# A change to a kernel

A Trainium2 kernel in raw Bass. Each change is traced through the code before it is run; then its result is given, and at the end why.

## The inputs

From the reference program:

~~~python
kernel_name = 'mk_decoder_preln_d2_seqx_r4_d52c7d'
~~~

The reference program's inputs, by name, type and shape:

~~~text
x: float32 [2, 1024, 256]
ctx_1024: float32 [2, 64, 256]
L0_attn_Wq: float32 [256, 1024]
L0_attn_Wkv: float32 [256, 2048]
L0_attn_Wo: float32 [1024, 256]
L0_attn_bo: float32 [256]
L0_attn_rel_emb: float32 [32, 16]
L0_xattn_Wq: float32 [256, 512]
L0_xattn_Wk: float32 [256, 512]
L0_xattn_Wv: float32 [256, 512]
L0_xattn_Wo: float32 [512, 256]
L0_xattn_bo: float32 [256]
L0_ffn_norm_weight: float32 [256]
L0_ffn_gate_weight: bfloat16 [8, 256]
L0_ffn_gate_bias: bfloat16 [8]
L0_ffn_mlp1_weight: bfloat16 [8, 512, 256]
L0_ffn_mlp1_bias: bfloat16 [8, 512]
L0_ffn_mlp2_weight: bfloat16 [8, 256, 256]
L0_ffn_mlp2_bias: bfloat16 [8, 256]
L1_attn_la_wqs: float32 [16, 256, 64]
L1_attn_la_wks: float32 [16, 256, 64]
L1_attn_la_wvs: float32 [16, 256, 64]
L1_attn_la_pw: float32 [1024, 256]
L1_attn_la_pb: float32 [256]
L1_attn_la_g: float32 [256]
L1_attn_la_b: float32 [256]
L1_attn_lf_w1: float32 [256, 1024]
L1_attn_lf_b1: float32 [1024]
L1_attn_lf_w2: float32 [1024, 256]
L1_attn_lf_b2: float32 [256]
L1_attn_lf_g: float32 [256]
L1_attn_lf_b: float32 [256]
L1_attn_sa_wqs: float32 [16, 256, 64]
L1_attn_sa_wks: float32 [16, 256, 64]
L1_attn_sa_wvs: float32 [16, 256, 64]
L1_attn_sa_pw: float32 [1024, 256]
L1_attn_sa_pb: float32 [256]
L1_attn_sa_g: float32 [256]
L1_attn_sa_b: float32 [256]
L1_attn_pf_w1: float32 [256, 1024]
L1_attn_pf_b1: float32 [1024]
L1_attn_pf_w2: float32 [1024, 256]
L1_attn_pf_b2: float32 [256]
L1_attn_pf_g: float32 [256]
L1_attn_pf_b: float32 [256]
L1_xattn_W_qa: float32 [8, 256, 256]
L1_xattn_b_qa: float32 [8, 256]
L1_xattn_W_ka: float32 [8, 256, 256]
L1_xattn_b_ka: float32 [8, 256]
L1_xattn_W_va: float32 [8, 256, 256]
L1_xattn_b_va: float32 [8, 256]
L1_xattn_W_qt: float32 [8, 256, 256]
L1_xattn_b_qt: float32 [8, 256]
L1_xattn_W_kt: float32 [8, 256, 256]
L1_xattn_b_kt: float32 [8, 256]
L1_xattn_W_vt: float32 [8, 256, 256]
L1_xattn_b_vt: float32 [8, 256]
L1_xattn_W_o: float32 [8, 256, 256]
L1_xattn_b_o: float32 [8, 256]
L1_xattn_W_ffn: float32 [8, 256, 256]
L1_xattn_b_ffn: float32 [8, 256]
L1_xattn_gamma: float32 [8, 256]
L1_xattn_beta: float32 [8, 256]
L1_xattn_gating_factor: float32 [8]
L1_ffn_Wg: float32 [256, 8]
L1_ffn_A: float32 [8, 256, 16]
L1_ffn_B: float32 [8, 16, 256]
~~~

## The kernel

This version passes the check below. Parts that the changes do not touch are left out, as marked.

~~~python
import math
from contextlib import ExitStack, contextmanager
import numpy as np
import concourse.bass as bass
from concourse import mybir
F32 = mybir.dt.float32
F32R = mybir.dt.float32r
BF16 = mybir.dt.bfloat16
ALU = mybir.AluOpType
ACT = mybir.ActivationFunctionType
AX = mybir.AxisListType
P = 128
D = 256
KC = D // P
B, T = 2, 1024
N = B * T
CH = 512
NT = CH // P
NCH = N // CH
EPS = 1e-5
H0, DH = 16, 64
HP = H0 // 2
NKEY = 64
XH, WIN = 8, 4
# ... lines 25 to 27 left out
SEG = 32
FF = 1024
EH, EHD = 8, 32
# ... lines 31 to 34 left out
class Signals:
    def __init__(self, nc, ctx, phase):
        self.nc, self.ctx, self.phase, self.made = nc, ctx, phase, {}
    def __call__(self, name):
        if name not in self.made:
            self.made[name] = self.ctx.enter_context(self.nc.semaphore(f"{self.phase}_{name}"))
# ... lines 41 to 47 left out
        self.sig, self.banks, self.units = sig, banks, units
        self.at = {u: i for i, u in enumerate(units)}
# ... lines 50 to 73 left out
def norm_stats(v, sig, ln, x, st, mv, tiles):
    for t in range(tiles):
        v.bn_stats(st[:, t, :], x[:, t, :]).then_inc(sig(f"{ln}_stats"), 1)
    for t in range(tiles):
        v.wait_ge(sig(f"{ln}_stats"), t + 1)
        v.bn_aggr(mv[:, t, :], st[:, t, :]).then_inc(sig(f"{ln}_var"), 1)
def norm_rstd(g, sig, ln, mv, rs, mhalf, tiles):
    g.wait_ge(sig(f"{ln}_var"), tiles)
    g.tensor_scalar(rs[:, 0:tiles], mv[:, 0:tiles, 1], EPS, None, ALU.add).then_inc(sig(f"{ln}_eps"), 1)
    g.wait_ge(sig(f"{ln}_eps"), 1)
    g.tensor_tensor(rs[:, 0:tiles], rs[:, 0:tiles], mhalf[:, 0:tiles], ALU.pow).then_inc(sig(f"{ln}_rstd"), 1)
def norm_apply(v, sig, ln, x, out, mv, rs, tiles):
    v.wait_ge(sig(f"{ln}_rstd"), 1)
    for t in range(tiles):
        v.tensor_scalar(out[:, t, :], x[:, t, :], mv[:, t, 0:1], rs[:, t:t + 1],
                        ALU.subtract, ALU.mult).then_inc(sig(f"{ln}_h"), 1)
# ... lines 90 to 92 left out
        bank = banks.take(pe, f"{stage}", k)
# ... lines 94 to 96 left out
def columns_act(a, sig, banks, stage, cols):
    for k in range(KC):
        a.wait_ge(sig(f"{stage}_ps"), k + 1)
        a.activation(cols[:, k, :], banks(stage, k), ACT.Copy).then_inc(sig(f"{stage}_out"), 1)
def rows_pe(pe, sig, banks, stage, cols, weight, pieces, width=D):
    for u in range(NT // 2):
        bank = banks.take(pe, stage, u)
# ... lines 104 to 109 left out
def top_two(v, sig, name, chain, logits, rev, w, combine):
# ... lines 111 to 131 left out
    v.tensor_tensor(combine[:, :, :], one[:, :, :], two[:, :, :], ALU.add).then_inc(sig(f"{name}_combine"), 1)
# ... lines 133 to 140 left out
def setup(nc, A, S, K, psum):
    with ExitStack() as ctx:
        sig = Signals(nc, ctx, "s")
        def sb(name, shape, dt=F32):
            return ctx.enter_context(nc.sbuf_tensor(f"s_{name}", shape, dt))
# ... lines 146 to 153 left out
        be, wev, bev = sb("be", [P, 4, KC]), sb("wev", [P, 2, KC, D]), sb("bev", [P, D])
# ... lines 155 to 159 left out
        with nc.Block() as block:
            @block.sync
            def _(sp):
                for dst, src in ((emb[:, :], A["rel_emb"]), (hot[:, :], A["hot"])):
                    sp.dma_start(dst, src).then_inc(sig("ld_table"), 16)
                for dst, src in ((ctxT[:, :, :], A["ctxT"]), (pe_[:, :, :], A["posT"]),
                                 (wk[:, :, :], A["b_wk"]), (wv[:, :, :], A["b_wv"])):
                    sp.dma_start(dst, src).then_inc(sig("ld_b"), 16)
                for dst, src in ((we[:, :, :, :], A["e_wk"]), (be[:, :, :], A["e_bk"]), (wev[:, :, :, :], A["e_wv"]),
                                 (bev[:, :], A["e_bv"]), (cs[:, :, :], A["e_kcs"]), (gate[:, :], A["e_gate"])):
                    sp.dma_start(dst, src).then_inc(sig("ld_e"), 16)
                sp.wait_ge(sig("table_out"), 4)
                sp.dma_start(S["table"][:, :], table[:, :]).then_inc(sig("st"), 16)
                sp.wait_ge(sig("zeroed"), 3)
                for wn in range(B * WIN):
                    sp.dma_start(S["vb"][wn, :, :], zero[:, :]).then_inc(sig("st_zero"), 16)
                sp.wait_ge(sig("st_zero"), 16 * B * WIN)
                sp.wait_ge(sig("bv_out"), 1)
                for h in range(XH):
                    dst = S["vb"].rearrange("w (h k) n -> h w k n", h=XH)[h, :, :, h * DH:(h + 1) * DH]
                    sp.dma_start(dst, vrow[:, h * DH:(h + 1) * DH]).then_inc(sig("st"), 16)
                sp.wait_ge(sig("kb_out"), 2)
                sp.dma_start(S["kb"].rearrange("w p n -> p w n"),
                             kb[:, :, :, :].rearrange("p w h k -> p w (h k)")).then_inc(sig("st"), 16)
                sp.wait_ge(sig("ek_out"), 2 * 4)
                sp.dma_start(S["ek"].rearrange("b p n -> p b n"),
                             ek[:, :, :, :, :].rearrange("p b s m k -> p b (s m k)")).then_inc(sig("st"), 16)
                sp.wait_ge(sig("ev_out"), 1)
                sp.dma_start(S["ev"].rearrange("b p n -> p b n"), ev[:, :, :]).then_inc(sig("st"), 16)
                sp.wait_ge(sig("st"), 16 * (1 + XH + 3))
            @block.gpsimd
            def _(g):
                g.memset(zero[:, :], 0.0).then_inc(sig("zeroed"), 1)
                g.memset(kb[:, :, :, :], 0.0).then_inc(sig("zeroed"), 1)
                g.memset(ek[:, :, :, :, :], 0.0).then_inc(sig("zeroed"), 1)
                g.wait_ge(sig("ld_b"), 16 * 4)
                for b in range(B):
                    g.tensor_tensor(hc[:, :, b * NKEY:(b + 1) * NKEY], ctxT[:, :, b * NKEY:(b + 1) * NKEY],
                                    pe_[:, :, :], ALU.add).then_inc(sig("hc"), 1)
            @block.scalar
            def _(a):
                a.dma_start(w[:, :, :], A["a_wqkv"].rearrange("h p n -> p h n")).then_inc(sig("ld_w"), 16)
                for c in range(4):
                    a.wait_ge(sig("table_ps"), c + 1)
                    a.activation(table[:, c * 512:(c + 1) * 512], psum[0:H0, c, :], ACT.Copy).then_inc(sig("table_out"), 1)
                a.wait_ge(sig("ld_w"), 16)
                a.activation(whi[:, :, :], w[:, :, :], ACT.Copy).then_inc(sig("w_hi"), 1)
# ... lines 207 to 216 left out
                a.dma_start(S["wqkv"].rearrange("h p s n -> p s h n")[:, 0, :, :], whi[:, :, :].bitcast(F32)).then_inc(sig("st_w"), 16)
                a.dma_start(S["wqkv"].rearrange("h p s n -> p s h n")[:, 1, :, :], wlo[:, :, :].bitcast(F32)).then_inc(sig("st_w"), 16)
                a.wait_ge(sig("st_w"), 32)
            @block.tensor
            def _(pe):
# ... lines 222 to 225 left out
                pe.wait_ge(sig("hc"), B)
                for hp in range(4):
                    for k in range(KC):
                        last = pe.matmul(psum[:, 4, hp * P:(hp + 1) * P], wk[:, k, hp * P:(hp + 1) * P], hc[:, k, :],
# ... lines 230 to 244 left out
                for s in range(2):
                    for b in range(B):
# ... lines 247 to 252 left out
            def _(v):
                chain = Chain(v, sig("v_chain"))
                v.wait_ge(sig("w_hi"), 1)
                v.tensor_tensor(wlo[:, :, :], w[:, :, :], whi[:, :, :].bitcast(F32), ALU.subtract).then_inc(sig("w_lo"), 1)
# ... lines 257 to 260 left out
                chain(v.tensor_scalar(gate[:, :], gate[:, :], EHD ** -0.5, None, ALU.mult))
                for s in range(2):
                    v.wait_ge(sig("ek_ps"), s + 1)
                    for m in range(KC):
                        i = 2 * s + m
                        for sw, dst in ((0, t1), (1, t2)):
                            chain(v.scalar_tensor_tensor(dst[:, i, :], psum[:, 6 + s, (sw * KC + m) * P:(sw * KC + m + 1) * P],
                                                         be[:, 2 * s + sw, m:m + 1], cs[:, sw, :], ALU.add, ALU.mult))
                        chain(v.tensor_tensor(t1[:, i, :], t1[:, i, :], t2[:, i, :], ALU.add))
                        chain(v.tensor_scalar(t1[:, i, :], t1[:, i, :], gate[:, 0:1] if s else EHD ** -0.5, None, ALU.mult))
                    for h in range(4):
                        rows = slice(h * EHD, (h + 1) * EHD)
                        for b in range(B):
                            last = v.tensor_copy(ek[rows, b, s, :, h * NKEY:(h + 1) * NKEY],
                                                 t1[rows, 2 * s:2 * s + 2, b * NKEY:(b + 1) * NKEY])
                        last.then_inc(sig("ek_out"), 1)
                v.wait_ge(sig("ev_ps"), 1)
                v.tensor_tensor(ev[:, :, :], psum[:, 0, :].rearrange("p (b n) -> p b n", b=B),
                                over_tiles(bev[:, :], B), ALU.add).then_inc(sig("ev_out"), 1)
        sig.clear()
def self_attention(nc, A, S, K, psum):
    ident, mhalf = K["ident"], K["mhalf"]
    tiles = N // P
    with ExitStack() as ctx:
        def sb(name, shape, dt=F32):
            return ctx.enter_context(nc.sbuf_tensor(f"a_{name}", shape, dt))
        hT = [sb("hT_hi", [P, KC, N], F32R), sb("hT_lo", [P, KC, N], F32R)]
        with ExitStack() as inner:
            sig = Signals(nc, inner, "an")
            x = inner.enter_context(nc.sbuf_tensor("an_x", [P, tiles, D], F32))
            h = inner.enter_context(nc.sbuf_tensor("an_h", [P, tiles, D], F32))
            st = inner.enter_context(nc.sbuf_tensor("an_st", [P, tiles, 6], F32))
            mv = inner.enter_context(nc.sbuf_tensor("an_mv", [P, tiles, 2], F32))
            rs = inner.enter_context(nc.sbuf_tensor("an_rs", [P, tiles], F32))
            units = [(k, c) for c in range(NCH) for k in range(KC)]
            with nc.Block() as block:
                @block.sync
                def _(sp):
                    sp.dma_start(x[:, :, :], A["x_rev"].rearrange("(t p) d -> p t d", p=P)).then_inc(sig("ld"), 16)
                @block.gpsimd
                def _(g):
                    norm_rstd(g, sig, "n", mv, rs, mhalf, tiles)
                @block.tensor
                def _(pe):
                    for u, (k, c) in enumerate(units):
                        pe.wait_ge(sig("n_h"), NT * (c + 1))
                        for t in range(NT):
                            last = pe.transpose(psum[:, u, t * P:(t + 1) * P], h[:, c * NT + t, k * P:(k + 1) * P], ident[:, :])
                        last.then_inc(sig("hT_ps"), 1)
                @block.scalar
                def _(a):
                    for u, (k, c) in enumerate(units):
                        a.wait_ge(sig("hT_ps"), u + 1)
                        a.activation(hT[0][:, k, c * CH:(c + 1) * CH], psum[:, u, :], ACT.Copy).then_inc(sig("hT_hi"), 1)
                @block.vector
                def _(v):
                    v.wait_ge(sig("ld"), 16)
                    norm_stats(v, sig, "n", x, st, mv, tiles)
                    norm_apply(v, sig, "n", x, h, mv, rs, tiles)
                    for u, (k, c) in enumerate(units):
                        v.wait_ge(sig("hT_hi"), u + 1)
                        cols = slice(c * CH, (c + 1) * CH)
                        v.tensor_tensor(hT[1][:, k, cols], psum[:, u, :], hT[0][:, k, cols].bitcast(F32), ALU.subtract)
# ... lines 324 to 354 stand in the diff
                sp.dma_start(W[:, :, :, :].rearrange("p s k n -> p s (k n)").bitcast(F32),
# ... lines 356 to 377 stand in the diff
                    else:
                        for t in range(NT):
                            tile = slice(b * T + c * CH + t * P, b * T + c * CH + (t + 1) * P)
                            for i, (ws, hs, k) in enumerate(parts):
                                last = pe.matmul(bank[:, t * P:(t + 1) * P], hT[hs][:, k, tile], W[:, ws, k, 2 * P:3 * P],
# ... lines 383 to 436 stand in the diff
                            last = a.activation(Q[0:DH, hl, b, (1 - c) * CH:(2 - c) * CH],
                                                psum[hl * DH:(hl + 1) * DH, u % 8, ::-1], ACT.Copy, scale=-DH ** -0.5)
                        elif what == "k":
                            for half in range(2):
                                last = a.activation(KH[half * DH:(half + 1) * DH, hl, b, c * CH:(c + 1) * CH], rows, ACT.Copy)
# ... lines 442 to 479 stand in the diff
                            tok = slice((1 - c) * CH, (2 - c) * CH)
                            last = v.scalar_tensor_tensor(Q[DH:2 * DH, hl, b, tok], psum[hl * DH:(hl + 1) * DH, u % 8, ::-1],
                                                          -DH ** -0.5, Q[0:DH, hl, b, tok].bitcast(F32), ALU.mult, ALU.subtract)
                        elif what == "k":
                            tok = slice(c * CH, (c + 1) * CH)
# ... lines 485 to 533 stand in the diff
            queues = [pairs[i::2] for i in range(2)]
            @block.sync
            def _(sp):
                for dst, src in queues[0]:
                    sp.dma_start(dst, src).then_inc(loaded, 16)
                sp.wait_ge(loaded, 16 * len(pairs))
            @block.scalar
            def _(a):
                for dst, src in queues[1]:
                    a.dma_start(dst, src).then_inc(loaded, 16)
                a.wait_ge(loaded, 16 * len(pairs))
        nc.gpsimd.sem_clear(loaded)
        nc.all_engine_barrier()
def cross_and_mixture(nc, A, S, K, psum):
    ident, identb, mhalf, rev = K["ident"], K["identb"], K["mhalf"], K["rev"]
    with ExitStack() as ctx:
        sig = Signals(nc, ctx, "b")
        def sb(name, shape, dt=F32):
            return ctx.enter_context(nc.sbuf_tensor(f"b_{name}", shape, dt))
        wo, bwq, bwo = sb("wo", [P, HP, D]), sb("wq", [P, KC, 512]), sb("bwo", [P, 4, D])
        w1 = sb("w1", [P, KC, E0 * 2 * I0], BF16)
        w2b, w2 = sb("w2b", [P, E0, KC, D], BF16), sb("w2", [P, E0, KC, D])
        gw, gb = sb("gw", [P, KC, E0], BF16), sb("gb", [P, E0], BF16)
        b1b, b1 = sb("b1b", [P, E0, 2, KC], BF16), sb("b1", [P, E0, 2, KC])
        b2b, b2 = sb("b2b", [E0, D], BF16), sb("b2", [E0, D])
        bo_a, bo_b, nw = sb("bo_a", [P, D]), sb("bo_b", [P, D]), sb("nw", [P, D])
        load(nc, [(wo[:, :, :], A["a_wo"]), (bwq[:, :, :], A["b_wq"]), (bwo[:, :, :], A["b_wo"]),
                  (w1[:, :, :], A["m_w1"]), (w2b[:, :, :, :], A["m_w2"]), (gw[:, :, :], A["m_gw"]),
                  (gb[:, :], A["m_gb"]), (b1b[:, :, :, :], A["m_b1"]), (b2b[:, :], A["m_b2"]),
                  (bo_a[:, :], A["a_bo"]), (bo_b[:, :], A["b_bo"]), (nw[:, :], A["m_nw"])])
        with nc.Block() as block:
            @block.vector
            def _(v):
                v.tensor_copy(w2[:, :, :, :], w2b[:, :, :, :])
                v.tensor_copy(b2[:, :], b2b[:, :])
                v.tensor_copy(b1[:, :, 0, :], b1b[:, :, 0, :])
                v.tensor_scalar(b1[:, :, 1, :], b1b[:, :, 1, :], 1.0, None, ALU.add)
        oT = sb("oT", [P, HP, CH])
        x, h, x1, x2 = (sb(n, [P, NT, D]) for n in ("x", "h", "x1", "x2"))
        hT = sb("hT", [P, KC, CH])
        st, mv, rs = sb("st", [P, NT, 6]), sb("mv", [P, NT, 2]), sb("rs", [P, NT])
# ... lines 575 to 578 left out
        pT = sb("pT", [P, CH])
# ... lines 580 to 596 left out
        with nc.Fori(0, B) as b, nc.Fori(0, 2) as half, turn(nc, sig) as block:
            c = b * 2 + half
            def rows(t):
                return t[bass.ds(c * CH, CH), :].rearrange("(t p) d -> p t d", p=P)
            @block.sync
            def _(sp):
                sp.dma_start(x[:, :, :], rows(A["x"])).then_inc(sig("ld_x"), 16)
                sp.dma_start(oT[:, :, :], S["oT"][:, :, bass.ds(c * CH, CH)].rearrange("h p n -> p h n")).then_inc(sig("ld_o"), 16)
                sp.dma_start(kb[:, :, :], S["kb"][bass.ds(c * 2, 2), :, :].rearrange("w p n -> p w n")).then_inc(sig("ld_kv"), 16)
                sp.dma_start(vb[:, :, :], S["vb"][bass.ds(c * 2, 2), :, :].rearrange("w p n -> p w n")).then_inc(sig("ld_kv"), 16)
                sp.wait_ge(sig("x3"), 1)
                sp.dma_start(rows(S["x3"]), h[:, :, :]).then_inc(sig("st"), 16)
                grid = S["x3p"].rearrange("(b i h t l) d -> b h l i t d", b=B, i=SEG, h=2, t=NT)
                for l in range(4):
                    sp.dma_start(grid[bass.ds(b, 1), bass.ds(half, 1), l, :, :, :].rearrange("b h i t d -> (b h i) t d"),
                                 h[l * SEG:(l + 1) * SEG, :, :]).then_inc(sig("st"), 16)
                sp.wait_ge(sig("st"), 16 * 5)
            @block.tensor
            def _(pe):
                pe.wait_ge(sig("ld_o"), 16)
                rows_pe(pe, sig, banks, "ay", oT, wo, HP)
                columns_pe(pe, sig, banks, "bT", h, ident, "bn_h", NT)
# ... lines 619 to 627 left out
                for t in range(NT):
                    for m in range(4):
                        cols = slice(t * P + m * 2 * WK, t * P + (m + 1) * 2 * WK)
# ... lines 631 to 635 left out
                for t in range(NT):
                    last = pe.transpose(bank[:, t * P:(t + 1) * P],
                                        pr[:, t * XH:(t + 1) * XH, :].rearrange("p g k -> p (g k)"), ident[:, :])
# ... lines 639 to 661 left out
                def up(e):
                    for n in range(4):
                        m, part = n // 2, n % 2
                        bank = banks.take(pe, "m1", 4 * e + n)
                        at = e * 2 * I0 + part * I0 + m * P
# ... lines 667 to 699 left out
            def _(a):
                columns_act(a, sig, banks, "bT", hT)
                for m in range(4):
                    a.wait_ge(sig("bq_ps"), m + 1)
                    a.activation(qT[:, m, :], banks("bq", m), ACT.Copy, scale=DH ** -0.5).then_inc(sig("bq_out"), 1)
# ... lines 705 to 707 left out
                a.activation(pT[:, :], banks("bp", 0), ACT.Copy).then_inc(sig("bp_out"), 1)
                for m in range(4):
                    a.wait_ge(sig("bv_ps"), m + 1)
                    a.activation(bo[:, m, :], banks("bv", m), ACT.Copy).then_inc(sig("bv_out"), 1)
                for k in range(KC):
                    a.wait_ge(sig("mT_ps"), k + 1)
                    a.activation(nT[:, k, :], banks("mT", k).bitcast(BF16)[:, 0:CH], ACT.Copy).then_inc(sig("mT_out"), 1)
# ... lines 715 to 723 left out
                a.activation(cT[:, :], banks("mc", 0)[0:E0, :], ACT.Copy).then_inc(sig("mc_out"), 1)
# ... lines 725 to 727 left out
            def _(g):
                g.wait_ge(sig("ld_x"), 16)
                g.tensor_tensor(x[:, :, :], x[:, :, :], over_tiles(bo_a[:, :], NT), ALU.add).then_inc(sig("x_bo"), 1)
                norm_rstd(g, sig, "bn", mv, rs, mhalf, NT)
                g.wait_ge(sig("ay_out"), 2)
                g.tensor_tensor(x[:, :, :], x1[:, :, :], over_tiles(bo_b[:, :], NT), ALU.add).then_inc(sig("x1_bo"), 1)
                g.wait_ge(sig("b_inv"), 1)
                g.tensor_tensor(pr[:, :, :], pr[:, :, :], spread(mx[:, :], WK), ALU.mult).then_inc(sig("b_probs"), 1)
                norm_rstd(g, sig, "mn", mv, rs, mhalf, NT)
                g.wait_ge(sig("m_ss"), NT)
                g.tensor_scalar(ss[:, :], ss[:, :], 1.0 / D, EPS, ALU.mult, ALU.add).then_inc(sig("m_ms"), 1)
                g.wait_ge(sig("m_ms"), 1)
                g.tensor_tensor(ss[:, :], ss[:, :], mhalf[:, 0:NT], ALU.pow).then_inc(sig("m_rms"), 1)
                for j in range(2 * E0):
# ... lines 742 to 744 left out
                    g.tensor_tensor(gs[:, j % 2, :], gate[:, j % 2, :], sg[:, j % 2, :], ALU.mult).then_inc(sig("m_gs"), 1)
                g.wait_ge(sig("m_out"), 1)
                g.tensor_tensor(h[:, :, :], x2[:, :, :], mo[:, :, :], ALU.add).then_inc(sig("x3"), 1)
            @block.vector
            def _(v):
                chain = Chain(v, sig("v_chain"))
                def add_rows(stage, base, ready, out):
                    v.wait_ge(sig(ready), 1)
                    for u in range(2):
                        v.wait_ge(sig(f"{stage}_ps"), u + 1)
                        v.tensor_tensor(out[:, 2 * u:2 * u + 2, :], banks(stage, u).rearrange("p (t d) -> p t d", t=2),
                                        base[:, 2 * u:2 * u + 2, :], ALU.add).then_inc(sig(f"{stage}_out"), 1)
# ... lines 757 to 763 left out
                v.tensor_tensor(pr[:, :, :], s, spread(mx[:, :], WK), ALU.subtract).then_inc(sig("bs_out"), 1)
                v.wait_ge(sig("b_exp"), 1)
                chain(v.tensor_reduce(mx[:, :], pr[:, :, :], AX.X, ALU.add))
                v.reciprocal(mx[:, :], mx[:, :]).then_inc(sig("b_inv"), 1)
# ... lines 768 to 770 left out
                for t in range(NT):
                    v.wait_ge(sig("mn_h"), t + 1)
                    v.scalar_tensor_tensor(junk[:, t, :], xc[:, t, :], 1.0, xc[:, t, :], ALU.mult, ALU.mult,
                                           accum_out=ss[:, t:t + 1]).then_inc(sig("m_ss"), 1)
                v.wait_ge(sig("m_rms"), 1)
                for t in range(NT):
                    v.scalar_tensor_tensor(nr[:, t, :], xc[:, t, :], ss[:, t:t + 1], nw[:, :],
                                           ALU.mult, ALU.mult).then_inc(sig("m_normed"), 1)
                v.wait_ge(sig("mg_ps"), 1)
                v.tensor_tensor(lg[:, :, :], banks("mg", 0)[:, 0:NT * E0].rearrange("p (t e) -> p t e", t=NT),
                                over_tiles(gb[:, :], NT), ALU.add).then_inc(sig("mg_out"), 1)
# ... lines 782 to 784 left out
                def clipped(j):
# ... lines 786 to 789 left out
                    v.tensor_scalar(gate[:, j % 2, :], banks("m1", 2 * j), b1[:, e, 0, m:m + 1], LIMIT,
                                    ALU.add, ALU.min).then_inc(sig("m_gate"), 1)
# ... lines 792 to 794 left out
                    v.tensor_scalar(lin[:, j % 2, :], banks("m1", 2 * j + 1), b1[:, e, 1, m:m + 1], LIMIT + 1.0,
                                    ALU.add, ALU.min).then_inc(sig("m1_out"), 2)
                def activated(j):
# ... lines 798 to 802 left out
                    v.scalar_tensor_tensor(act[:, e % 2, m, :], lin[:, j % 2, :], 1.0 - LIMIT, gs[:, j % 2, :],
                                           ALU.max, ALU.mult).then_inc(sig("m_act"), 1)
# ... lines 805 to 829 left out
def group_attention(nc, A, S, K, psum, ph, normed_first):
    ident, mhalf, eye = K["ident"], K["mhalf"], K["eye"]
    src = S["x3"] if normed_first else S["a2p"]
    with ExitStack() as ctx:
        sig = Signals(nc, ctx, ph)
        def sb(name, shape, dt=F32):
            return ctx.enter_context(nc.sbuf_tensor(f"{ph}_{name}", shape, dt))
# ... lines 837 to 850 left out
        oT = sb("oT", [P, HP, CH])
        st, mv, rs = sb("st", [P, NT, 6]), sb("mv", [P, NT, 2]), sb("rs", [P, NT])
        h1 = qT
        with nc.Block() as block:
            @block.gpsimd
            def _(g):
                g.memset(blocks[:, :, :, :], 0.0)
# ... lines 858 to 863 left out
        with nc.Fori(0, B) as b, nc.Fori(0, 2) as half, turn(nc, sig) as block:
            c = b * 2 + half
            def rows(t):
                return t[bass.ds(c * CH, CH), :].rearrange("(t p) d -> p t d", p=P)
            @block.sync
            def _(sp):
                sp.dma_start(x[:, :, :] if normed_first else e[:, :, :], rows(src)).then_inc(sig("ld_x"), 16)
                if not normed_first:
                    sp.dma_start(x[:, :, :], rows(S["x3p"])).then_inc(sig("ld_res"), 16)
                sp.wait_ge(sig("result"), 1)
                if normed_first:
                    grid = S["a2p"].rearrange("(b i h t l) d -> b h l i t d", b=B, i=SEG, h=2, t=NT)
                    for l in range(4):
                        sp.dma_start(grid[bass.ds(b, 1), bass.ds(half, 1), l, :, :, :].rearrange("b h i t d -> (b h i) t d"),
                                     z[l * SEG:(l + 1) * SEG, :, :]).then_inc(sig("st"), 16)
                    sp.wait_ge(sig("st"), 16 * 4)
                else:
                    sp.dma_start(rows(S["x4p"]), z[:, :, :]).then_inc(sig("st"), 16)
                    sp.wait_ge(sig("st"), 16)
            @block.tensor
            def _(pe):
# ... lines 885 to 902 left out
                def scores(t):
                    for par in range(2):
                        bank = banks.take(pe, "ds", 2 * t + par)
                        half_rows = slice(par * DH, (par + 1) * DH)
                        for m in range(HP):
                            for s in range(P // SEG):
                                tok = slice(t * P + s * SEG, t * P + (s + 1) * SEG)
                                last = pe.matmul(bank[s * SEG:(s + 1) * SEG, m * SEG:(m + 1) * SEG],
                                                 qT[half_rows, m, tok], kT[half_rows, m, tok], start=True, stop=True)
                        last.then_inc(sig("ds_ps"), 1)
                def values(t):
                    pe.wait_ge(sig("d_blocks"), t + 1)
                    pe.wait_ge(sig("dv_out"), 2 * (t + 1))
                    for n in range(2):
                        bank = banks.take(pe, "do", 2 * t + n)
                        for i in range(4):
                            m = 4 * n + i
                            for par in range(2):
                                last = pe.matmul(bank[par * DH:(par + 1) * DH, i * P:(i + 1) * P],
                                                 val[:, t, (2 * m + par) * DH:(2 * m + par + 1) * DH],
                                                 blocks[:, t % 2, par * HP + m, :], start=True, stop=True)
                        last.then_inc(sig("do_ps"), 1)
# ... lines 925 to 941 left out
            def _(a):
# ... lines 943 to 966 left out
            def _(g):
# ... lines 968 to 997 left out
            def _(v):
# ... lines 999 to 1016 left out
                def inverse(t):
                    v.wait_ge(sig("d_exp"), t + 1)
                    chain(v.tensor_reduce(mx[:, t % 2, :], pr[:, t % 2, :, :], AX.X, ALU.add))
                    v.reciprocal(mx[:, t % 2, :], mx[:, t % 2, :]).then_inc(sig("d_inv"), 1)
                def transposed(t):
# ... lines 1022 to 1024 left out
                    for s in range(P // SEG):
                        part = slice(s * SEG, (s + 1) * SEG)
# ... lines 1027 to 1047 left out
def context_and_low_rank(nc, A, S, K, psum, out):
    ident, mhalf, rev = K["ident"], K["mhalf"], K["rev"]
    with ExitStack() as ctx:
        sig = Signals(nc, ctx, "e")
        def sb(name, shape, dt=F32):
            return ctx.enter_context(nc.sbuf_tensor(f"e_{name}", shape, dt))
# ... lines 1054 to 1068 left out
        pT = sb("pT", [P, EH, CH])
        oT = sb("oT", [P, KC, CH])
        st, mv, rs = sb("st", [P, NT, 6]), sb("mv", [P, NT, 2]), sb("rs", [P, NT])
# ... lines 1072 to 1081 left out
        with nc.Fori(0, B) as b, nc.Fori(0, 2) as half, turn(nc, sig) as block:
            c = b * 2 + half
            @block.sync
            def _(sp):
                sp.dma_start(x[:, :, :], S["x4p"][bass.ds(c * CH, CH), :].rearrange("(t p) d -> p t d", p=P)).then_inc(sig("ld_x"), 16)
                sp.dma_start(cs[:, :, :].rearrange("p s n -> p (s n)"),
                             A["e_cs"][bass.ds(half, 1), :, :].rearrange("a p n -> (a p) n")).then_inc(sig("ld_cs"), 16)
                sp.dma_start(ek[:, :, :, :].rearrange("p s m k -> p (s m k)"),
                             S["ek"][bass.ds(b, 1), :, :].rearrange("a p n -> (a p) n")).then_inc(sig("ld_kv"), 16)
                sp.dma_start(ev[:, :], S["ev"][bass.ds(b, 1), :, :].rearrange("a p n -> (a p) n")).then_inc(sig("ld_kv"), 16)
                sp.wait_ge(sig("fo_out"), 2)
                grid = out.rearrange("b (j h t l) d -> b h l j t d", j=SEG, h=2, t=NT)
                for l in range(4):
                    sp.dma_start(grid[bass.ds(b, 1), bass.ds(half, 1), l, :, :, :].rearrange("b h j t d -> (b h j) t d"),
                                 h[l * SEG:(l + 1) * SEG, :, :]).then_inc(sig("st"), 16)
                sp.wait_ge(sig("st"), 16 * 4)
            @block.tensor
            def _(pe):
# ... lines 1100 to 1110 left out
                def scores(i):
                    t, m = i // KC, i % KC
                    bank = banks.take(pe, "es", i).rearrange("p (h k) -> p h k", h=4)
                    for s in range(2):
                        last = pe.matmul(bank[:, :, s * NKEY:(s + 1) * NKEY], qT[:, s, m, t * P:(t + 1) * P],
                                         ek[:, s, m, :].rearrange("p (h k) -> p h k", h=4), start=True, stop=True)
                    last.then_inc(sig("es_ps"), 1)
# ... lines 1118 to 1154 left out
            def _(a):
# ... lines 1156 to 1161 left out
                for i in range(NU):
                    t, m = i // KC, i % KC
                    a.wait_ge(sig("es_out"), i + 1)
                    part = pr[:, t, 4 * m:4 * m + 4, :]
# ... lines 1166 to 1179 left out
            def _(g):
                norm_rstd(g, sig, "en", mv, rs, mhalf, NT)
                g.wait_ge(sig("en_h"), NT)
                g.tensor_tensor(hb[:, :, :], h[:, :, :], over_tiles(vec[:, 0, :], NT), ALU.add).then_inc(sig("h_bo"), 1)
                for i in range(4):
                    s, m = i // 2, i % 2
                    g.wait_ge(sig("eq_out"), 2 * (i + 1))
                    g.tensor_tensor(qT[:, s, m, :], qT[:, s, m, :], turned[:, i % 2, :], ALU.add).then_inc(sig("e_q"), 1)
                for i in range(NU):
                    t, m = i // KC, i % KC
                    g.wait_ge(sig("e_inv"), i + 1)
                    part = pr[:, t, 4 * m:4 * m + 4, :]
                    g.tensor_tensor(part, part, spread(mx[:, i, :], P), ALU.mult).then_inc(sig("e_probs"), 1)
                chain = Chain(g, sig("g_chain"))
                norm_rstd(g, sig, "yn", mv, rs, mhalf, NT)
                g.wait_ge(sig("yn_h"), NT)
                chain(g.tensor_tensor(h[:, :, :], h[:, :, :], over_tiles(vec[:, 1, :], NT), ALU.mult))
                g.tensor_tensor(h[:, :, :], h[:, :, :], over_tiles(vec[:, 2, :], NT), ALU.add).then_inc(sig("e_xn"), 1)
                norm_rstd(g, sig, "fn", mv, rs, mhalf, NT)
            @block.vector
            def _(v):
# ... lines 1201 to 1205 left out
                for n in range(8):
# ... lines 1207 to 1210 left out
                    dst = turned[:, n // 2 % 2, :] if sw else qT[:, s, m, :]
# ... lines 1212 to 1219 left out
                def inverse(i):
                    t, m = i // KC, i % KC
                    v.wait_ge(sig("e_exp"), i + 1)
                    chain(v.tensor_reduce(mx[:, i, :], pr[:, t, 4 * m:4 * m + 4, :], AX.X, ALU.add))
                    v.reciprocal(mx[:, i, :], mx[:, i, :]).then_inc(sig("e_inv"), 1)
# ... lines 1225 to 1261 left out
def program(nc, A, out):
    def scratch(name, shape, dt=F32):
        return nc.dram_tensor(name, shape, dt, kind="Internal").ap()
    S = {"table": scratch("table", [H0, 2 * T]), "wqkv": scratch("wqkv", [HP, P, 2, KC * 3 * P]),
# ... lines 1266 to 1269 left out
    with ExitStack() as ctx:
        K = {name: ctx.enter_context(nc.sbuf_tensor(name, shape, dt))
             for name, shape, dt in (("ident", [P, P], F32), ("identb", [P, P], BF16), ("eye", [P, SEG], F32),
                                     ("rev", [P, E0], F32), ("mhalf", [P, N // P], F32))}
        psum = ctx.enter_context(nc.psum_tensor("psum", [P, 8, 512], F32))
        load(nc, [(K["ident"][:, :], A["ident"]), (K["eye"][:, :], A["eye"]), (K["rev"][:, :], A["rev"])])
        with nc.Block() as block:
            @block.vector
            def _(v):
                v.tensor_copy(K["identb"][:, :], K["ident"][:, :])
                v.memset(K["mhalf"][:, :], -0.5)
# ... lines 1281 to 1294 left out
def _tables():
# ... lines 1296 to 1312 left out
    return {"hot": hot, "posT": _pieces(sinus.T), "e_kcs": rotary(np.tile(np.arange(NKEY), B)), "e_cs": cs,
            "ident": np.eye(P, dtype=f32), "eye": np.tile(np.eye(SEG, dtype=f32), (P // SEG, 1)),
# ... lines 1315 to 1319 left out
def _layout(i):
# ... lines 1321 to 1326 left out
    def turned(names):
        ws, bs = [], []
# ... lines 1329 to 1377 left out
~~~

## The check

Each version is built for the chip and then run in the instruction-level simulator with its race detector on. The run must end, and the outputs must be finite and agree with the reference within bounds. A version can fail by a data race, a semaphore race, a deadlock, NaN or inf, wrong values, a read of memory that it has not written, or a refusal by the build. The simulator fills memory that was never written with NaN and refuses most reads of bytes that still belong to an earlier tile.

## Change 1, to the kernel above

~~~diff
--- before.py
+++ after.py
@@ -324,31 +324,34 @@
             sig.clear()
         sig = Signals(nc, ctx, "a")
         KT = T // P
+        GQ = 2 * P
+        GS = 2 * GQ // P
         W = sb("W", [P, 2, KC, 3 * P], F32R)
         Q = sb("Q", [P, 2, B, T], F32R)
         KH = sb("KH", [P, 2, B, T], F32R)
         KL = sb("KL", [P, 2, B, T], F32R)
-        V = sb("V", [P, B, KT, 2, 2 * DH], F32R)
+        V = sb("V", [P, B, KT, P])
         strip = sb("strip", [P, 2, STRIP])
         RING = 4
         sm = sb("sm", [P, RING, T])
-        mn, rsum = sb("mn", [P, 2 * RING]), sb("rsum", [P, 2 * RING])
-        GQ = 2 * P
-        PH, PL = sb("PH", [P, 2, KT, GQ], F32R), sb("PL", [P, 2, KT, GQ], F32R)
-        tmp = sb("tmp", [DH, 2, GQ])
+        mn, rsum = sb("mn", [P, 2 * GS]), sb("rsum", [P, 2 * GS])
+        pT = sb("pT", [P, 2, 2, KT, GQ])
+        inv = sb("inv", [P, 2, GQ])
         o = sb("o", [P, B, T])
         proj = []
         for b in range(B):
             proj += [(what, b, c) for c in range(2) for what in ("q", "k")] + [("v", b, c) for c in range(2)]
-        steps = [(hl, b, qt) for hl in range(2) for b in range(B) for qt in range(KT)]
-        NS, NG = len(steps), len(steps) // 2
-        LEAD = 4
+        steps = [(b, qt, hl) for b in range(B) for qt in range(KT) for hl in range(2)]
+        NS, NG = len(steps), len(steps) // GS
         def load_strip(eng, hp, hl):
             row = S["table"][bass.ds(hp * 2 + hl, 1), :]
             band = bass.AP(row.tensor, row.offset, [[1, P], [1, STRIP]])
             eng.dma_start(strip[:, hl, :], band).then_inc(sig(f"ld_strip{hl}"), 16)
         def scores_bank(n):
             return psum[:, 2 * (n % 2):2 * (n % 2) + 2, :].rearrange("p b n -> p (b n)")
+        def probs(n, j):
+            _, qt, hl = steps[n]
+            return pT[:, n // GS % 2, hl, 4 * j:4 * j + 4, (qt % 2) * P:(qt % 2 + 1) * P]
         with nc.Fori(0, HP) as hp, turn(nc, sig) as block:
             @block.sync
             def _(sp):
@@ -356,22 +359,22 @@
                              S["wqkv"][bass.ds(hp, 1), :, :, :].rearrange("a p s n -> p (a s) n")).then_inc(sig("ld_w"), 16)
                 load_strip(sp, hp, 0)
                 load_strip(sp, hp, 1)
-                for i, (hl, b) in enumerate((hl, b) for hl in range(2) for b in range(B)):
-                    sp.wait_ge(sig("o_out"), 4 * (i + 1))
-                    sp.dma_start(S["oT"][bass.ds(hp, 1), hl * DH:(hl + 1) * DH, b * T:(b + 1) * T].rearrange("a p n -> (a p) n"),
-                                 o[hl * DH:(hl + 1) * DH, b, :]).then_inc(sig("st"), 16)
-                sp.wait_ge(sig("st"), 16 * 4)
+                for b in range(B):
+                    sp.wait_ge(sig("o_out"), NG // B * (b + 1))
+                    sp.dma_start(S["oT"][bass.ds(hp, 1), :, b * T:(b + 1) * T].rearrange("a p n -> (a p) n"),
+                                 o[:, b, :]).then_inc(sig("st"), 16)
+                sp.wait_ge(sig("st"), 16 * B)
             @block.tensor
             def _(pe):
                 pe.wait_ge(sig("ld_w"), 16)
                 for u, (what, b, c) in enumerate(proj):
                     if u >= 8:
-                        pe.wait_ge(sig("proj_lo"), u - 7)
+                        pe.wait_ge(sig("proj_out"), u - 7)
                     bank = psum[:, u % 8, :]
                     tok = slice(b * T + c * CH, b * T + (c + 1) * CH)
+                    parts = [(ws, hs, k) for ws, hs in ((0, 0), (1, 0), (0, 1)) for k in range(KC)]
                     if what in "qk":
                         col = slice(0, P) if what == "q" else slice(P, 2 * P)
-                        parts = [(ws, hs, k) for ws, hs in ((0, 0), (1, 0), (0, 1)) for k in range(KC)]
                         for i, (ws, hs, k) in enumerate(parts):
                             last = pe.matmul(bank, W[:, ws, k, col], hT[hs][:, k, tok],
                                              start=i == 0, stop=i == len(parts) - 1)
@@ -383,54 +386,62 @@
                                                  start=i == 0, stop=i == len(parts) - 1)
                     last.then_inc(sig("proj_ps"), 1)
                 def scores(n):
-                    hl, b, qt = steps[n]
+                    b, qt, hl = steps[n]
                     if n >= 2:
                         pe.wait_ge(sig("biased"), n - 1)
                     else:
-                        pe.wait_ge(sig("proj_lo"), len(proj))
+                        pe.wait_ge(sig("proj_out"), len(proj))
                     for c in range(2):
                         for part, kk in enumerate((KH, KL)):
                             last = pe.matmul(psum[:, 2 * (n % 2) + c, :], Q[:, hl, b, qt * P:(qt + 1) * P],
                                              kk[:, hl, b, c * CH:(c + 1) * CH], start=part == 0, stop=part == 1)
                     last.then_inc(sig("scores"), 1)
                 def transposed(n):
-                    pe.wait_ge(sig("scaled"), n + 1)
-                    for j in range(2):
+                    pe.wait_ge(sig("exps"), n + 1)
+                    for j, emptied in enumerate(("pT_act", "pT_dve")):
                         if n >= 1:
-                            pe.wait_ge(sig("p_lo"), 2 * (n - 1) + j + 1)
-                        elif n == 0:
-                            pe.wait_ge(sig("proj_lo"), len(proj))
+                            pe.wait_ge(sig(emptied), n)
                         for k in range(4):
                             kt = 4 * j + k
                             last = pe.transpose(psum[:, 4 + j, k * P:(k + 1) * P], sm[:, n % RING, kt * P:(kt + 1) * P], ident[:, :])
                         last.then_inc(sig("p_ps"), 1)
-                def values(g):
-                    hl, b, _ = steps[2 * g]
-                    pe.wait_ge(sig("p_lo"), 4 * (g + 1))
-                    if g >= 2:
-                        pe.wait_ge(sig("o_out"), g - 1)
-                    for kt in range(KT):
-                        for part, pp in enumerate((PH, PL)):
-                            last = pe.matmul(psum[:, 6 + g % 2, 0:GQ], V[:, b, kt, hl, :], pp[:, g % 2, kt, :],
-                                             start=kt == 0 and part == 0, stop=kt == KT - 1 and part == 1)
-                    last.then_inc(sig("o_ps"), 1)
-                for n in range(LEAD):
-                    scores(n)
+                def values(g, part):
+                    b = steps[GS * g][0]
+                    if part == 0:
+                        pe.wait_ge(sig("pT_act"), GS * (g + 1))
+                        pe.wait_ge(sig("pT_dve"), GS * (g + 1))
+                        if g >= 2:
+                            pe.wait_ge(sig("o_out"), g - 1)
+                    per = KT // GS
+                    for kt in range(part * per, (part + 1) * per):
+                        for hl in range(2):
+                            rows = slice(hl * DH, (hl + 1) * DH)
+                            last = pe.matmul(psum[rows, 6 + g % 2, 0:GQ], V[:, b, kt, rows], pT[:, g % 2, hl, kt, :],
+                                             start=kt == 0, stop=kt == KT - 1)
+                    if part == GS - 1:
+                        pe.wait_ge(sig("inverse"), g + 1)
+                        for i in range(GS):
+                            t, hl = i // 2, i % 2
+                            at = g % 2 * GS + i
+                            last = pe.matmul(psum[hl * DH:(hl + 1) * DH, 6 + g % 2, GQ + t * P:GQ + (t + 1) * P],
+                                             rsum[:, at:at + 1].broadcast_to([P, DH]), ident[:, :], start=True, stop=True)
+                        last.then_inc(sig("o_ps"), 1)
+                scores(0)
+                scores(1)
                 for n in range(NS):
-                    if n + LEAD < NS:
-                        scores(n + LEAD)
+                    if n >= GS:
+                        values(n // GS - 1, n % GS)
                     transposed(n)
-                    if n % 2 and n >= 3:
-                        values((n - 3) // 2)
-                values(NG - 1)
+                    if n + 2 < NS:
+                        scores(n + 2)
+                for part in range(GS):
+                    values(NG - 1, part)
             @block.scalar
             def _(a):
                 for u, (what, b, c) in enumerate(proj):
+                    if what == "v":
+                        continue
                     a.wait_ge(sig("proj_ps"), u + 1)
-                    bank = psum[:, u % 8, :]
-                    if what == "v":
-                        last = a.activation(V[:, b, c * NT:(c + 1) * NT, :, 0:DH],
-                                            bank.rearrange("p (t h d) -> p t h d", t=NT, h=2), ACT.Copy)
                     for hl in range(2):
                         rows = psum[hl * DH:(hl + 1) * DH, u % 8, :]
                         if what == "q":
@@ -442,38 +453,37 @@
                     last.then_inc(sig("proj_hi"), 1)
                 def exps(n):
                     a.wait_ge(sig("biased"), n + 1)
+                    at = n % (2 * GS)
+                    if n >= 2 * GS:
+                        a.wait_ge(sig("o_ps"), n // GS - 1)
                     a.activation(sm[:, n % RING, :], sm[:, n % RING, :], ACT.Exp, scale=-1.0,
-                                 bias=mn[:, n % 8:n % 8 + 1], accum_out=rsum[:, n % 8:n % 8 + 1]).then_inc(sig("exps"), 1)
-                def second_half(g):
+                                 bias=mn[:, at:at + 1], accum_out=rsum[:, at:at + 1]).then_inc(sig("exps"), 1)
+                def spread_inverse(g):
                     a.wait_ge(sig("o_ps"), g + 1)
                     if g >= 2:
                         a.wait_ge(sig("o_out"), g - 1)
-                    a.activation(tmp[:, g % 2, :], psum[DH:2 * DH, 6 + g % 2, 0:GQ], ACT.Copy).then_inc(sig("o_low"), 1)
+                    a.activation(inv[:, g % 2, :], psum[:, 6 + g % 2, GQ:2 * GQ], ACT.Copy).then_inc(sig("inv_out"), 1)
                 exps(0)
-                exps(1)
                 for n in range(NS):
-                    if n + 2 < NS:
-                        exps(n + 2)
-                    g = n // 2
-                    if n % 2 == 0 and g >= 2:
-                        a.wait_ge(sig("o_ps"), g - 1)
-                    for j in range(2):
-                        a.wait_ge(sig("p_ps"), 2 * n + j + 1)
-                        a.activation(PH[:, g % 2, 4 * j:4 * j + 4, (n % 2) * P:(n % 2 + 1) * P],
-                                     psum[:, 4 + j, :].rearrange("p (k q) -> p k q", k=4), ACT.Copy).then_inc(sig("p_hi"), 1)
-                    if n % 2 == 0 and n >= 4:
-                        second_half((n - 4) // 2)
-                second_half(NG - 2)
-                second_half(NG - 1)
+                    if n + 1 < NS:
+                        exps(n + 1)
+                    g = n // GS
+                    if n % GS == 0 and g >= 2:
+                        spread_inverse(g - 2)
+                    a.wait_ge(sig("p_ps"), 2 * n + 1)
+                    a.activation(probs(n, 0), psum[:, 4, :].rearrange("p (k q) -> p k q", k=4), ACT.Copy).then_inc(sig("pT_act"), 1)
+                spread_inverse(NG - 2)
+                spread_inverse(NG - 1)
             @block.vector
             def _(v):
+                split = 0
                 for u, (what, b, c) in enumerate(proj):
-                    v.wait_ge(sig("proj_hi"), u + 1)
-                    bank = psum[:, u % 8, :]
                     if what == "v":
-                        last = v.tensor_tensor(V[:, b, c * NT:(c + 1) * NT, :, DH:2 * DH],
-                                               bank.rearrange("p (t h d) -> p t h d", t=NT, h=2),
-                                               V[:, b, c * NT:(c + 1) * NT, :, 0:DH].bitcast(F32), ALU.subtract)
+                        v.wait_ge(sig("proj_ps"), u + 1)
+                        last = v.tensor_copy(V[:, b, c * NT:(c + 1) * NT, :], psum[:, u % 8, :].rearrange("p (t n) -> p t n", t=NT))
+                    else:
+                        split += 1
+                        v.wait_ge(sig("proj_hi"), split)
                     for hl in range(2):
                         rows = psum[hl * DH:(hl + 1) * DH, u % 8, :]
                         if what == "q":
@@ -485,49 +495,39 @@
                             for half in range(2):
                                 part = slice(half * DH, (half + 1) * DH)
                                 last = v.tensor_tensor(KL[part, hl, b, tok], rows, KH[part, hl, b, tok].bitcast(F32), ALU.subtract)
-                    last.then_inc(sig("proj_lo"), 1)
+                    last.then_inc(sig("proj_out"), 1)
                 def biased(n):
-                    hl, b, qt = steps[n]
+                    b, qt, hl = steps[n]
                     if n >= RING:
                         v.wait_ge(sig("p_ps"), 2 * (n - RING + 1))
                     v.wait_ge(sig("scores"), n + 1)
-                    if n % (2 * KT) == 0:
+                    if n < 2:
                         v.wait_ge(sig(f"ld_strip{hl}"), 16)
+                    at = n % (2 * GS)
                     v.tensor_tensor_reduce(out=sm[:, n % RING, :], in0=scores_bank(n), in1=strip[:, hl, qt * P:qt * P + T],
                                            scale=1.0, scalar=HUGE, op0=ALU.add, op1=ALU.min,
-                                           accum_out=mn[:, n % 8:n % 8 + 1]).then_inc(sig("biased"), 1)
-                def inverse(n):
-                    v.wait_ge(sig("exps"), n + 1)
-                    v.reciprocal(rsum[:, n % 8:n % 8 + 1], rsum[:, n % 8:n % 8 + 1]).then_inc(sig("inverse"), 1)
-                def add_halves(g):
-                    hl, b, qt = steps[2 * g]
-                    v.wait_ge(sig("o_low"), g + 1)
-                    v.tensor_tensor(o[hl * DH:(hl + 1) * DH, b, qt * P:qt * P + GQ], psum[0:DH, 6 + g % 2, 0:GQ],
-                                    tmp[:, g % 2, :], ALU.add).then_inc(sig("o_out"), 1)
-                for n in range(3):
-                    biased(n)
-                inverse(0)
+                                           accum_out=mn[:, at:at + 1]).then_inc(sig("biased"), 1)
+                def normed(g):
+                    b, qt, _ = steps[GS * g]
+                    v.wait_ge(sig("inv_out"), g + 1)
+                    v.tensor_tensor(o[:, b, qt * P:qt * P + GQ], psum[:, 6 + g % 2, 0:GQ], inv[:, g % 2, :],
+                                    ALU.mult).then_inc(sig("o_out"), 1)
+                biased(0)
+                biased(1)
                 for n in range(NS):
-                    if n + 3 < NS:
-                        biased(n + 3)
-                    if n + 1 < NS:
-                        inverse(n + 1)
-                    g = n // 2
-                    for j in range(2):
-                        v.wait_ge(sig("p_hi"), 2 * n + j + 1)
-                        dst = (slice(None), g % 2, slice(4 * j, 4 * j + 4), slice((n % 2) * P, (n % 2 + 1) * P))
-                        v.tensor_tensor(PL[dst], psum[:, 4 + j, :].rearrange("p (k q) -> p k q", k=4),
-                                        PH[dst].bitcast(F32), ALU.subtract).then_inc(sig("p_lo"), 1)
-                    if n % 2 == 0 and n >= 4:
-                        add_halves((n - 4) // 2)
-                add_halves(NG - 2)
-                add_halves(NG - 1)
-            @block.gpsimd
-            def _(g):
-                for n in range(NS):
-                    g.wait_ge(sig("inverse"), n + 1)
-                    g.tensor_scalar(sm[:, n % RING, :], sm[:, n % RING, :], rsum[:, n % 8:n % 8 + 1], None,
-                                    ALU.mult).then_inc(sig("scaled"), 1)
+                    if n + 2 < NS:
+                        biased(n + 2)
+                    g = n // GS
+                    if n % GS == GS - 1:
+                        v.wait_ge(sig("exps"), GS * (g + 1))
+                        part = rsum[:, g % 2 * GS:(g % 2 + 1) * GS]
+                        v.reciprocal(part, part).then_inc(sig("inverse"), 1)
+                    if n % GS == 0 and g >= 2:
+                        normed(g - 2)
+                    v.wait_ge(sig("p_ps"), 2 * n + 2)
+                    v.tensor_copy(probs(n, 1), psum[:, 5, :].rearrange("p (k q) -> p k q", k=4)).then_inc(sig("pT_dve"), 1)
+                normed(NG - 2)
+                normed(NG - 1)
 def load(nc, pairs):
     with nc.semaphore("load") as loaded:
         with nc.Block() as block:
~~~

### Trace

1. Hunks in order.
- Hunk 1: `GQ = 256`, `GS = 4`. `V` becomes plain F32 `[P, B, KT, P]`. `mn` and `rsum` get 8 columns. `pT [P,2,2,KT,GQ]` and `inv [P,2,GQ]` replace `PH`, `PL`, `tmp`. `steps` is reordered to `(b, qt, hl)`, NS = 32, NG = 8. New helper `probs`.
- Hunk 2: two stores wait on `o_out` at 4 and 8, `st` at 32. `proj_lo` is renamed `proj_out`. `parts` moves up.
- Hunk 3: PE `scores`, `transposed` (waits `exps`, `pT_act`, `pT_dve`), `values(g, part)` into banks 6/7, a broadcast matmul of `rsum`, a new loop order. ScalarE skips "v".
- Hunk 4: `exps`, `spread_inverse`, ScalarE copy of bank 4, VectorE copy of "v", counter `split`.
- Hunk 5: `biased`, `normed`, grouped reciprocal, VectorE copy of bank 5. The GpSimd block goes.

2. Projection. `proj` has 12 units: q, k, q, k, v, v per batch. ScalarE increments `proj_hi` for 8 units, and `split` runs 1..8 over the same units. VectorE increments `proj_out` 12 times in unit order. PE reuses bank `u % 8` at u = 8..11 after `proj_out >= u - 7`. `scores(0)` waits `proj_out >= 12`, which covers `Q`, `KH`, `KL` and `V`. A "v" bank is read by VectorE alone, after `proj_ps >= u + 1`. This part closes.

3. Issue order of the main loops.
- PE: s0, s1; per n: `values(n//4 - 1, n%4)` for n ≥ 4, `transposed(n)`, `scores(n+2)`.
- ScalarE: e0; per n: `exps(n+1)`, `spread_inverse(g-2)` at n = 8, 12, …, 28, copy of bank 4.
- VectorE: b0, b1; per n: `biased(n+2)`, reciprocal at n%4 = 3, `normed(g-2)` at n = 8, 12, …, copy of bank 5.

4. Is there a cycle through `biased`? `biased(n+2)` needs `scores >= n+3`, and PE issues `scores(n+2)` after `transposed(n)`. `transposed(n)` needs `exps >= n+1`, `pT_act >= n`, `pT_dve >= n`, all from trip n−1 of the other engines. `scores(n+2)` needs `biased >= n+1`, issued two trips earlier. ScalarE's `exps(n+1)` needs `biased >= n+2`, issued in VectorE trip n−1. Every edge points to an earlier trip or to an earlier PE instruction.

5. Is there a cycle through `o_ps`? At ScalarE trip 7, `exps(8)` waits `o_ps >= 8//4 - 1 = 1`. PE raises it in `values(0, 3)` at the head of trip 7, which needs `inverse >= 1` from VectorE trip 3. PE reaches trip 7 after `transposed(6)` (`exps >= 7`, from ScalarE trip 5) and `scores(8)`. None needs `exps(8)`. At PE trip 12, `values(2, 0)` waits `pT_act`, `pT_dve >= 12` (trip 11) and `o_out >= 1` (`normed(0)`, VectorE trip 8). `spread_inverse(2)` at trip 16 waits `o_out >= 1`, long met. In the tail, `values(6, 3)` runs in trip 31 and `values(7, 0)` waits `o_out >= 6` from trip 28. Final counts: `o_ps` 8, `inv_out` 8, `o_out` 8, matching waits 4 and 8. No deadlock forms.

6. Banks 0–5. `scores(n)` reuses its bank pair after `biased >= n - 1`. Bank 4 is read by ScalarE alone, bank 5 by VectorE alone, and each is rewritten only after its reader's counter reaches n. `p_ps` comes from PE alone, two per trip, so `2n+1` and `2n+2` name the right transposes. The removed `proj_lo` wait at n = 0 is covered by the chain `proj_out >= 12`, `scores`, `biased`, `exps >= 1`.

7. `sm` ring, with the `scaled` wait removed. `biased(n)` overwrites slot `n % 4` after `p_ps >= 2(n-3)`, the last transpose of step n−4, which had waited `exps >= n-3`. That chain also orders the reuse of `mn[:, n % 8]`.

8. `rsum` reuse. `exps(n)` for n ≥ 8 writes the half last used by group n//4 − 2 and waits `o_ps >= n//4 - 1`, the last broadcast matmul of that group, itself behind `inverse`. The reciprocal waits `exps >= 4(g+1)`. With i = 0..3, steps of a group are (qt, 0), (qt, 1), (qt+1, 0), (qt+1, 1), so `t, hl = i // 2, i % 2` fits.

9. Is `pT` overwritten while PE still reads it? Group g writes half `g % 2`, last read by `values(g-2)`, completed at `o_ps >= g-1`. On ScalarE, `spread_inverse(g-2)` precedes the first copy and waits `o_ps >= g-1`. On VectorE, `normed(g-2)` precedes the first copy and waits `inv_out >= g-1`, which follows that. Four steps fill hl 0/1 × both query halves × kt 0..7, and `values` waits 4(g+1) on both counters, so every byte read was written.

10. Banks 6/7. PE writes bank `6 + g % 2` after `o_out >= g-1`. ScalarE reads columns 256..511 after `o_ps`, VectorE reads 0..255 after `inv_out`, so the readers are serialised. `inv` is rewritten only after `o_out >= g-1`. ScalarE reads all 128 partitions × 256 columns, and the four broadcast matmuls cover them.

11. Do interleaved accumulation groups clear each other? hl 0 writes partitions 0–63, hl 1 partitions 64–127. The Trainium skill, "PSUM — Partial Sum Buffer", states that `first_mm` clears bits only on the quadrants written, so the two groups are independent. The `start=True` broadcast matmuls clear bits of those quadrants but not data, and follow kt = 7 in program order. The Trainium skill, "TensorE: Matmul & The Clock Gate", states that matmuls start and end in that order. The value sums stay intact.

12. Values. `lhsT[k, m] = 1/rsum[k]` against `ident` yields `out[m, q] = 1/rsum[q]`, the scale that column q of `o` needs. `pT` holds unnormalised exponentials in plain fp32, and `normed` multiplies. Strip waits for n = 0, 1 cover hl 0 and 1. The store for b waits groups 4b..4b+3. `pT` is 32 KiB, the same as `PH` plus `PL`, and `V` halves.

13. Legality. `normed` has one PSUM input. F32 stationary and moving operands match, and output partition starts are 0 and 64. The zero-step stationary operand `broadcast_to([P, DH])` is new; whether the build accepts it, the Trainium skill does not say.

14. Weighing. No wait cycle, unwritten read or unordered access follows from the printed lines. The riskiest new access is VectorE's overwrite of `pT` at n = 8, closed by `v.wait_ge(sig("inv_out"), g + 1)` in `normed`. The residual risks are a refusal of the broadcast operand, then precision. The version is expected to pass.

Verdict before the run: it passes the check (chance of passing: 72 in 100).

### Result

The version passed the check.

## Why change 1 passed

A near version failed with a semaphore race:

~~~text
SemaphoreRace: PE (I-666) waits for semaphore $138 a_proj_out >= 1, which can be met by DVE (I-1649) (incremented it to 1) and also by DVE (I-1664) (incremented it to 5): on hardware the wait may pass after either.
~~~

From that version to this one:

~~~diff
--- before.py
+++ after.py
@@ -440,8 +440,7 @@
             def _(a):
                 for u, (what, b, c) in enumerate(proj):
+                    if what == "v":
+                        continue
                     a.wait_ge(sig("proj_ps"), u + 1)
-                    bank = psum[:, u % 8, :]
-                    if what == "v":
-                        last = a.activation(V[:, b, c * NT:(c + 1) * NT, :], bank.rearrange("p (t n) -> p t n", t=NT), ACT.Copy)
                     for hl in range(2):
                         rows = psum[hl * DH:(hl + 1) * DH, u % 8, :]
@@ -478,6 +477,12 @@
             @block.vector
             def _(v):
+                split = 0
                 for u, (what, b, c) in enumerate(proj):
-                    v.wait_ge(sig("proj_hi"), u + 1)
+                    if what == "v":
+                        v.wait_ge(sig("proj_ps"), u + 1)
+                        last = v.tensor_copy(V[:, b, c * NT:(c + 1) * NT, :], psum[:, u % 8, :].rearrange("p (t n) -> p t n", t=NT))
+                    else:
+                        split += 1
+                        v.wait_ge(sig("proj_hi"), split)
                     for hl in range(2):
                         rows = psum[hl * DH:(hl + 1) * DH, u % 8, :]
@@ -491,8 +496,5 @@
                                 part = slice(half * DH, (half + 1) * DH)
                                 last = v.tensor_tensor(KL[part, hl, b, tok], rows, KH[part, hl, b, tok].bitcast(F32), ALU.subtract)
-                    if what == "v":
-                        v.sem_inc(sig("proj_out"), 1)
-                    else:
-                        last.then_inc(sig("proj_out"), 1)
+                    last.then_inc(sig("proj_out"), 1)
                 def biased(n):
                     b, qt, hl = steps[n]
~~~

The exposed place is the projection counter `proj_out`, which PE uses to reuse a bank: `pe.wait_ge(sig("proj_out"), u - 7)`. At u = 8 the wait is `>= 1` and must mean that VectorE has finished reading bank 0 for unit 0.

The near version raised the counter for a "v" unit with `v.sem_inc(sig("proj_out"), 1)`, attached to no engine instruction. The Trainium skill, "PSUM — Partial Sum Buffer", gives the rule: a sequencer-only increment waits for earlier instructions to be dispatched, not completed, so the increment belongs on the producing instruction. Units run q, k, q, k, v, v, so the fifth increment is the first "v" unit. That matches the message: PE (I-666) waiting `a_proj_out >= 1` can be met by I-1649 (to 1) or I-1664 (to 5). On a chip PE could then overwrite bank 0 before unit 0's read had finished (not run).

This version gives VectorE real work for "v", `v.tensor_copy(V[...], psum[:, u % 8, :]...)` behind `proj_ps >= u + 1`, and ends all 12 units with `last.then_inc(sig("proj_out"), 1)`. Each increment fires on completion from one FIFO queue. `split` keeps the `proj_hi` waits at 1..8, since ScalarE now skips "v". The earlier kernel was protected the same way by `last.then_inc(sig("proj_lo"), 1)`.

The trace in hindsight. Step 2 decided it: "VectorE increments `proj_out` 12 times in unit order". It did not say why the order holds, namely that every increment rides on an engine instruction. Step 4 leaves out the prologue in "`scores(n+2)` needs `biased >= n+1`, issued two trips earlier": `biased(n)` supplies that count, which is trip n−2 only for n ≥ 2; for n = 0 and 1 it comes from the prologue `biased(0)`, `biased(1)`. Its "Every edge points to an earlier trip or to an earlier PE instruction" is too strong: `biased(n+2)` in VectorE trip n waits for `scores(n+2)`, which PE issues in the same trip n. PE's trip n waits only on the prologue or earlier trips of the other engines, so the no-cycle finding stands. The result settles step 13's doubt: the build accepts `broadcast_to([P, DH])` as the stationary operand, and plain fp32 `pT` and `V` meet the bounds in the simulator. Behaviour of that operand on a chip is not run.

To carry over. When an engine's work for some loop units is moved or dropped, check that each increment of a counter that other engines wait on is still attached with `then_inc` to a completing engine instruction, or, if issued as a bare `sem_inc`, that it is ordered, for each wait that does not count it, after that wait or after the increments which that wait counts. Recount the wait values of every counter that now skips units.
